# A change to a kernel

A Trainium2 kernel in raw Bass. Each change is traced through the code before it is run; then its result is given, and at the end why.

## The inputs

From the reference program:

~~~python
kernel_name = 'mk_xattn_ffn_d1_seqx_r4_57a114'
~~~

The reference program's inputs, by name, type and shape:

~~~text
x: float32 [2, 1024, 256]
ctx_1024: float32 [2, 77, 256]
mask_BxS2_if1: int32 [2, 77]
L0_xattn_W: float32 [256, 256]
L0_xattn_diagonal: float32 [256]
L0_ffn_in_proj_w: float32 [768, 256]
L0_ffn_in_proj_b: float32 [768]
L0_ffn_out_proj_w: float32 [256, 256]
L0_ffn_out_proj_b: float32 [256]
L0_ffn_ln1_g: float32 [256]
L0_ffn_ln1_b: float32 [256]
L0_ffn_ln2_g: float32 [256]
L0_ffn_ln2_b: float32 [256]
L0_ffn_wg: float32 [256, 8]
L0_ffn_w1: float32 [8, 256, 1024]
L0_ffn_b1: float32 [8, 1024]
L0_ffn_w2: float32 [8, 1024, 256]
L0_ffn_b2: float32 [8, 256]
~~~

## The kernel

This version passes the check below. Parts that the changes do not touch are left out, as marked.

~~~python
from contextlib import ExitStack
import concourse.bass as bass
from concourse import mybir
ALU = mybir.AluOpType
ACT = mybir.ActivationFunctionType
AX = mybir.AxisListType
F32 = mybir.dt.float32
BF16 = mybir.dt.bfloat16
I32 = mybir.dt.int32
P = 128
EPS = 1e-5
NEG = -10000.0
K, V, Q = 0, 1, 2
def block_kernel(nc, x, ctx_in, mask, w_x, diag, w_in, b_in, w_out, b_out, g1, be1, g2, be2,
                 wg, w1, b1, w2, b2, out, xdisp):
    L, N, D = x.shape
    S2 = ctx_in.shape[1]
    E, _, FF = w1.shape
    NJ = N // P
    T = L * NJ
    DC = D // P
    FT = FF // P
    H = 4
    HD = D // H
    CAP = L * N // E
    PW = L * D
    DW = 2 * D + 2
    GATE, TOK = 2 * D, 2 * D + 1
    NTOK = 2 * L * N
    TA0 = NJ - 2
    assert L == 2 and NJ == E and DC == 2 and FT == 8 and NJ % 2 == 0 and CAP == 2 * P
    with ExitStack() as ctx:
        def sb(name, shape, dt=F32):
            return ctx.enter_context(nc.sbuf_tensor(name, shape, dt))
        def sem(name):
            return ctx.enter_context(nc.semaphore(name))
        def bank(name):
            return ctx.enter_context(nc.psum_tensor(name, [P, 512], F32))
        x_sb = sb("x_sb", [P, NJ * PW])
        disp = sb("disp", [P, T, DW])
# ... lines 41 to 111 left out
        WW = 2 * DC * FF
# ... lines 113 to 123 left out
        before = sb("before", [P, P], BF16)
# ... lines 125 to 128 left out
        xeT = w1T[:, :, :].rearrange("p (b c) n -> p b c n", b=4)
        base = x_sb
        disp_f = disp[:, :, :].rearrange("p t w -> p (t w)")
        zo, zt = disp_f[:, 0:NJ * PW], disp_f[:, NJ * PW:2 * NJ * PW]
        TA, TB, WA, WB, AC, BQ, BV, BK = [bank(n) for n in
                                          ("tpA", "tpB", "w1tA", "w1tB", "w12acc", "psQ", "psVQ", "psKV")]
        xeT_banks, ye_banks, b12_banks = (TA, TB, AC), (BV, BK, BQ), (WA, WB)
        s_xl0, s_xl1, s_xlr = sem("x0_loaded"), sem("x1_loaded"), sem("xrest_loaded")
        s_wx, s_ctx, s_win, s_wo = sem("wx_loaded"), sem("ctx_loaded"), sem("win_loaded"), sem("wo_loaded")
        s_small, s_rows, s_b2 = sem("small_loaded"), sem("rows_loaded"), sem("b2_loaded")
        s_w1 = [sem("w1_loaded0"), sem("w1_loaded1")]
        s_w2 = [sem("w2_loaded0"), sem("w2_loaded1")]
        s_const, s_ident0, s_ident, s_tri, s_zero = sem("const_ready"), sem("ident_zeroed"), sem("ident_ready"), sem("tri_ready"), sem("zero_ready")
        s_wxT, s_woT, s_winT, s_ctxT, s_b1T = [sem(n) for n in ("wxT_psum", "woT_psum", "winT_psum", "ctxT_psum", "b1T_psum")]
        s_setT = sem("setup_transposes_copied")
        s_x2, s_x2n, s_dn, s_nm = sem("x2rep_psum"), sem("x2n_ready"), sem("b1T_ready"), sem("nmask_step")
        s_xn, s_xnTp, s_xnT = sem("xn_ready"), sem("xnT_psum"), sem("xnT_copied")
        s_x1p, s_x1 = sem("x1rep_psum"), sem("x1rep_ready")
        s_scp, s_shift, s_probs = sem("scores_psum"), sem("shifted_ready"), sem("probs_ready")
        s_prTp, s_prT, s_attp, s_xres = sem("probsT_psum"), sem("probsT_copied"), sem("attended_psum"), sem("xres_ready")
        s_h, s_hTp, s_hT, s_hd = sem("h_ready"), sem("hT_psum"), sem("hT_copied"), sem("hdiffT_ready")
        s_qp, s_kp, s_kvd, s_qv = sem("q_v_psum"), sem("k_v_diff_psum"), sem("k_v_diff_copied"), sem("q_v_biased")
        s_pd, s_pe2, s_o = sem("score_diff_ready"), sem("pair_exp_ready"), sem("o_ready")
        s_oTp, s_oT, s_prp = sem("oT_psum"), sem("oT_copied"), sem("projected_psum")
        s_r, s_y1 = sem("r_ready"), sem("y1_ready")
        s_y1Tp, s_y1T, s_lgp, s_lg = sem("y1T_psum"), sem("y1T_copied"), sem("logits_psum"), sem("logits_copied")
        s_wTp, s_wT = sem("w1T_psum"), sem("w1T_copied")
        s_w12p, s_w12, s_bp, s_b12 = sem("w12_psum"), sem("w12_copied"), sem("b12_step"), sem("b12_accumulated")
        s_hb, s_xb, s_y1c = sem("hb_ready"), sem("xb_ready"), sem("y1_kept")
        s_ln = {n: sem(f"ln_{n}_step") for n in "xhybz"}
        s_var = {n: sem(f"var_{n}_ready") for n in "xhybz"}
        s_ve = {n: sem(f"vareps_{n}_ready") for n in "xhybz"}
        s_rs = {n: sem(f"rstd_{n}_ready") for n in "xhybz"}
        s_att = sem("attention_step")
        s_g, s_gsh, s_gex, s_hot, s_pos = sem("router_step"), sem("gate_shifted"), sem("gate_exp"), sem("onehot_ready"), sem("positions_psum")
        s_slot = sem("slots_ready")
        s_zn, s_zw, s_based, s_bst = [sem(n) for n in ("zn_ready", "zw_ready", "base_ready", "base_stored")]
        s_b12p = sem("b12_psum")
        s_b12r = sem("b12_ready")
        s_zd, s_scat, s_xe = sem("dispatch_zeroed"), sem("scattered"), [sem(f"xe_loaded{e}") for e in range(E)]
        s_xeTp, s_xeT, s_yep, s_ye = sem("xeT_psum"), sem("xeT_copied"), sem("ye_psum"), sem("ye_ready")
        s_z, s_nmr, s_zh, s_zg, s_zo, s_out = sem("z_step"), sem("nmr_ready"), sem("z_normed"), sem("zg_ready"), sem("out_rows_ready"), sem("out_stored")
        x_t = x.rearrange("l (j p) d -> p l j d", p=P)
        x_v = x_sb[:, :].rearrange("p (j l d) -> p l j d", l=L, d=D)
        xe_rows = xdisp.rearrange("(e s p) d -> p e s d", s=2, p=P)
        out_rows = out.rearrange("l n d -> (l n) d")
        block = ctx.enter_context(nc.Block())
        def pair(t, j):
            return t[:, bass.ds(j * PW, PW)].rearrange("p (l d) -> p l d", l=L)
        def both(t):
            return t.rearrange("p (l d) -> p l d", l=L)
        @block.sync
        def _(sp):
            for l in range(L):
                sp.dma_start(x_v[:, l, 0:1, :], x_t[:, l, 0:1, :]).then_inc(s_xl0, 16)
            sp.dma_start(w_raw[:, :, :], w_x.rearrange("(c p) d -> p c d", p=P)).then_inc(s_wx, 16)
            sp.dma_start(ctx_sb[:, :, :], ctx_in.rearrange("l s d -> s l d")).then_inc(s_ctx, 16)
            for l in range(L):
                sp.dma_start(x_v[:, l, 1:2, :], x_t[:, l, 1:2, :]).then_inc(s_xl1, 16)
            sp.dma_start(win_raw[:, :, :], w_in.rearrange("(c p) d -> p c d", p=P)).then_inc(s_win, 16)
            sp.dma_start(wo_raw[:, :, :], w_out.rearrange("(c p) d -> p c d", p=P)).then_inc(s_wo, 16)
            sp.dma_start(w1_sb[:, 0, :, :], w1[0].rearrange("(c p) f -> p c f", p=P)).then_inc(s_w1[0], 16)
            sp.dma_start(w2_sb[:, 0, :, :], w2[0].rearrange("(t p) d -> p t d", p=P)).then_inc(s_w2[0], 16)
            for n, v in (("bq", b_in[0:D]), ("bv", b_in[2 * D:3 * D]), ("bo", b_out), ("g1", g1), ("be1", be1), ("g2", g2), ("be2", be2)):
                sp.dma_start(rows[n][:, :], v.partition_broadcast(P)).then_inc(s_rows, 16)
            for l in range(L):
                sp.dma_start(x_v[:, l, 2:NJ, :], x_t[:, l, 2:NJ, :]).then_inc(s_xlr, 16)
            sp.dma_start(w1_sb[:, 1, :, :], w1[1].rearrange("(c p) f -> p c f", p=P)).then_inc(s_w1[1], 16)
            sp.dma_start(w2_sb[:, 1, :, :], w2[1].rearrange("(t p) d -> p t d", p=P)).then_inc(s_w2[1], 16)
            sp.wait_ge(s_zero, 1)
            for q in range(4):
                sp.dma_start(xdisp[q * CAP * 2:(q + 1) * CAP * 2].rearrange("(p r) d -> p (r d)", p=P), zero[:, :]).then_inc(s_zd, 16)
            sp.wait_ge(s_zd, 16 * 4)
            sp.dma_start(b12, b2.rearrange("(a e) d -> a (e d)", a=1)).then_inc(s_b2, 16)
            out_t = out.rearrange("l (j p) d -> p l j d", p=P)
            with sp.Fori(1, NJ // 2) as i:
                for par in range(2):
                    e = i * 2 + par
                    sp.wait_ge(s_w12p, e - 1)
                    sp.dma_start(w1_sb[:, par, :, :], w1[bass.ds(e, 1)].rearrange("e (c p) f -> p (e c) f", p=P)).then_inc(s_w1[par], 16)
                    sp.wait_ge(s_b12, e - 1)
                    sp.dma_start(w2_sb[:, par, :, :], w2[bass.ds(e, 1)].rearrange("e (t p) d -> p (e t) d", p=P)).then_inc(s_w2[par], 16)
                    sp.wait_ge(s_based, e - 1)
                    sp.dma_start(out_t[:, :, bass.ds(e - 2, 1), :].rearrange("p l j d -> p (l j) d"), pair(base, e - 2)).then_inc(s_bst, 16)
            for j in range(NJ - 2, NJ):
                sp.wait_ge(s_based, j + 1)
                sp.dma_start(out_t[:, :, j], pair(base, j)).then_inc(s_bst, 16)
            sp.wait_ge(s_scat, 16 * T)
            sp.wait_ge(s_w12p, E)
            sp.wait_ge(s_b12, E)
            for e in range(E):
                sp.dma_start(slots[:, e, :, :], xe_rows[:, e]).then_inc(s_xe[e], 16)
            sp.wait_ge(s_out, 16 * 2 * E)
        @block.gpsimd
        def _(pool):
            pool.memset(ident[:, :], 0.0).then_inc(s_ident0, 1)
            pool.wait_ge(s_ident0, 1)
            pool.affine_select(out=ident[:, :], in_=ident[:, :], compare_op=ALU.not_equal, fill=1.0, base=0,
                               pattern=[[-1, P]], channel_multiplier=1).then_inc(s_ident, 1)
            pool.memset(epst[:, :], EPS).then_inc(s_const, 1)
            pool.memset(mhalf[:, :], -0.5).then_inc(s_const, 1)
            pool.wait_ge(s_const, 2)
            def rstd(n, j):
                pool.wait_ge(s_var[n], j + 1)
                if n == "z" and j:
                    pool.wait_ge(s_rs[n], j)
                var, dst = (mvz[:, j, :, 1], rsz[:, j, :]) if n == "z" else (mv[n][:, :, 1], rs[n][:, :])
                pool.tensor_tensor(ve[n][:, :], var, epst[:, :], ALU.add).then_inc(s_ve[n], 1)
                pool.wait_ge(s_ve[n], j + 1)
                pool.tensor_tensor(dst, ve[n][:, :], mhalf[:, :], ALU.pow).then_inc(s_rs[n], 1)
            def constants():
                pool.memset(ones[:, :], 1.0).then_inc(s_const, 1)
                pool.memset(onesb[:, :], 1.0).then_inc(s_zw, 1)
                pool.memset(before[:, :], 1.0).then_inc(s_tri, 1)
                pool.wait_ge(s_tri, 1)
                pool.affine_select(out=before[:, :], in_=before[:, :], compare_op=ALU.is_gt, fill=0.0, base=0,
                                   pattern=[[1, P]], channel_multiplier=-1).then_inc(s_const, 1)
                for e in range(E):
                    pool.memset(rev[:, e:e + 1], float(E - e)).then_inc(s_const, 1)
                for t in range(T):
                    pool.memset(tokrow[:, t:t + 1], float(t * P - NTOK)).then_inc(s_const, 1)
            def scatter(t):
                pool.indirect_dma_start(out=xdisp, out_offset=bass.IndirectOffsetOnAxis(ap=slot[:, t:t + 1], axis=0),
                                        in_=disp[:, t, :], in_offset=None,
                                        bounds_check=E * CAP - 1, oob_is_err=False).then_inc(s_scat, 16)
            def without_expert(j):
                pool.wait_ge(s_zn, j - 1)
                pool.tensor_tensor(both(zw[:, :]), both(zn[:, :]), rows["g2"][:, :].unsqueeze(1).broadcast_to([P, L, D]), ALU.mult).then_inc(s_zw, 1)
                pool.wait_ge(s_zw, j)
                pool.tensor_tensor(pair(base, j - 2), both(zw[:, :]),
                                   disp_lj[:, bass.ds(j - 2, 1), :, D:2 * D].rearrange("p j l d -> p (j l) d"), ALU.add).then_inc(s_based, 1)
            def step(j, par, cross, proj, ahead):
                if ahead:
                    rstd("x", j + 1)
                if proj:
                    rstd("y", j - 2)
                    rstd("b", j - 2)
                if cross:
                    rstd("h", j)
                    pool.wait_ge(s_xres, j * L + L)
                    pool.tensor_tensor(disp_lj[:, bass.ds(j, 1), :, D:2 * D].rearrange("p j l d -> p (j l) d"), both(xres[:, :]),
                                       rows["be2"][:, :].unsqueeze(1).broadcast_to([P, L, D]), ALU.add).then_inc(s_xb, 1)
                    pool.wait_ge(s_h, j + 1)
                    pool.tensor_tensor(both(hb[:, par, :]), both(h_sb[:, par % 2, :]), rows["bo"][:, :].unsqueeze(1).broadcast_to([P, L, D]), ALU.add).then_inc(s_hb, 1)
                if proj:
                    without_expert(j)
            rstd("x", 0)
            constants()
            pool.wait_ge(s_rows, 16 * 7)
            step(0, 0, True, False, True)
            pool.wait_ge(s_setT, 3)
            pool.wait_ge(s_wT, 1)
            pool.wait_ge(s_lg, 1)
            pool.wait_ge(s_y1T, 1)
            pool.memset(zero, 0.0).then_inc(s_zero, 1)
            step(1, 1, True, False, True)
            with pool.Fori(1, NJ // 2 - 1) as i:
                for par in range(2):
                    step(i * 2 + par, par, True, True, True)
            step(NJ - 2, 0, True, True, True)
            step(NJ - 1, 1, True, True, False)
            pool.wait_ge(s_zd, 16 * 4)
            pool.wait_ge(s_y1c, NJ - 2)
            pool.wait_ge(s_slot, 1)
# ... lines 293 to 307 left out
            for e in range(E):
# ... lines 309 to 311 left out
                if e == 0:
                    pool.wait_ge(s_bst, 16 * NJ)
                for s in range(2):
                    c = (e * 2 + s) * D
                    pool.indirect_dma_start(out=out_rows, out_offset=bass.IndirectOffsetOnAxis(ap=toki[:, e, s:s + 1], axis=0),
                                            in_=zo[:, c:c + D], in_offset=None,
                                            bounds_check=L * N - 1, oob_is_err=False).then_inc(s_out, 16)
        @block.scalar
        def _(act):
# ... lines 321 to 324 left out
            def copy(dst, src, done):
                act.activation(dst, src, ACT.Copy).then_inc(done, 1)
# ... lines 327 to 334 left out
            for n, b in enumerate((BQ, BV, BK)):
                copy(winT[:, :, n * D:(n + 1) * D], b[:, :].rearrange("p (c o) -> p c o", c=DC), (s_wT, s_setT, s_lg)[n])
            act.wait_ge(s_woT, 1)
            copy(woT[:, :, :].rearrange("p c o -> p (c o)"), TA[:, :], s_y1T)
            def w1T_copy(j, k):
                act.wait_ge(s_wTp, j * 4 + (k + 1))
                b = (WA, WB)[k % 2]
                copy(w1T[:, 2 * k:2 * k + 2, :].rearrange("p t d -> p (t d)"), b[:, :], s_wT)
            def w12_copy(e):
                act.wait_ge(s_w12p, e + 1)
                copy(w12[:, bass.ds(e * (DC * D), DC * D)], AC[:, :], s_w12)
            def gates(n, a, b):
                act.wait_ge(s_gsh, n)
                act.activation(gex[:, a:b, :], gsh[:, a:b, :], ACT.Exp).then_inc(s_gex, 1)
            def hT_copy(j):
                act.wait_ge(s_hTp, j)
                copy(hT[:, :, :].rearrange("p c n -> p (c n)"), TA[:, :], s_hT)
            def oT_copy(j, b=TA):
                act.wait_ge(s_oTp, j - 1)
                copy(oT[:, :, :].rearrange("p c n -> p (c n)"), b[:, :], s_oT)
            def kvd_copy(j):
                act.wait_ge(s_kp, j)
                copy(kvd[:, :], BK[:, :], s_kvd)
            def pair_exp(j):
                act.wait_ge(s_pd, j)
                act.activation(pe2[:, :, :], dm[:, :, :], ACT.Exp, scale=HD ** -0.5).then_inc(s_pe2, 1)
            def y1_copies(j, par):
                act.wait_ge(s_y1Tp, j - 1)
                copy(y1T[:, :, :].rearrange("p c n -> p (c n)"), TA[:, :], s_y1T)
                copy(disp_lj[:, bass.ds(j - 2, 1), :, 0:D].rearrange("p j l d -> p (j l) d"), both(y1[:, par, :]), s_y1c)
            def xnT_copy(j):
                act.wait_ge(s_xnTp, j + 1)
                copy(xnT[:, :, :].rearrange("p c n -> p (c n)"), TB[:, :], s_xnT)
            def x1T_relu(j):
                act.wait_ge(s_x1p, j + 1)
                act.activation(x1T[:, :, :].rearrange("p c n -> p (c n)"), TB[:, :], ACT.Relu).then_inc(s_x1, 1)
            def scores_exp(j):
                act.wait_ge(s_shift, j + 1)
                for l in range(L):
                    last = act.activation(probs[:, l, :], shifted[:, l, :], ACT.Exp, scale=-1.0,
                                          bias=nmax[:, l:l + 1], accum_out=esum[:, l:l + 1])
                last.then_inc(s_probs, 1)
            def probsT_copy(j):
                act.wait_ge(s_prTp, j + 1)
                copy(probsT[:, :], TB[0:S2, 256:512], s_prT)
# ... lines 380 to 394 left out
            with act.Fori(1, NJ // 2) as i:
                for par in range(2):
                    j = i * 2 + par
                    w1T_copy(j - 1, 0)
                    pair_exp(j - 1)
                    w1T_copy(j - 1, 1)
                    hT_copy(j)
                    xnT_copy(j)
                    oT_copy(j)
                    x1T_relu(j)
                    kvd_copy(j)
                    w1T_copy(j - 1, 2)
                    w1T_copy(j - 1, 3)
                    scores_exp(j)
                    probsT_copy(j)
                    y1_copies(j, par)
                    w12_copy(j - 1)
            w1T_copy(E - 1, 0)
            pair_exp(NJ - 1)
            w1T_copy(E - 1, 1)
            hT_copy(NJ)
            gates(1, 0, TA0)
            kvd_copy(NJ)
            oT_copy(NJ)
            w1T_copy(E - 1, 2)
            pair_exp(NJ)
            w1T_copy(E - 1, 3)
            oT_copy(NJ + 1, BQ)
            y1_copies(NJ, 0)
            w12_copy(E - 1)
            y1_copies(NJ + 1, 1)
            gates(2, TA0, T)
            def z_norm(e):
                act.wait_ge(s_nmr, e + 1)
                for s in range(2):
                    c = (e * 2 + s) * D
                    last = act.activation(zo[:, c:c + D], zt[:, c:c + D], ACT.Identity, scale=rsz[:, e, s:s + 1], bias=nmr[:, e, s:s + 1])
                last.then_inc(s_zh, 1)
            for e in range(E + 2):
                if e < E:
                    act.wait_ge(s_xeTp, e + 1)
                    copy(xeT[:, e % 4, :, :].rearrange("p c n -> p (c n)"), xeT_banks[e % 3][:, :], s_xeT)
                if e >= 2:
                    z_norm(e - 2)
        @block.vector
        def _(dve):
            def norm_stats(n, src, j, steps, at, rstd=True):
                for l in range(L):
                    dve.bn_stats(st[n][:, l, :], src[:, l, :]).then_inc(s_ln[n], 1)
                dve.wait_ge(s_ln[n], j * steps + (at + L))
                dve.tensor_copy(counts[:, :], st[n][:, :, 0])
                for l in range(L):
                    last = dve.bn_aggr(mv[n][:, l, :], st[n][:, l, :])
                last.then_inc(s_var[n], 1)
                if rstd:
                    dve.wait_ge(s_rs[n], j + 1)
            def normed(n, dst, src, l):
                return dve.tensor_scalar(dst, src, mv[n][:, l, 0:1], rs[n][:, l:l + 1], ALU.subtract, ALU.mult)
            def cross_in(j):
                norm_stats("x", pair(x_sb, j), j, 2, 0)
                for l in range(L):
                    last = normed("x", xn[:, l * D:(l + 1) * D], x_sb[:, bass.ds(j * PW + l * D, D)], l)
                last.then_inc(s_xn, 1)
            def scores_shift(j):
                dve.wait_ge(s_nm, 1)
                dve.wait_ge(s_scp, j + 1)
                for l in range(L):
                    last = dve.tensor_tensor_reduce(out=shifted[:, l, :], in0=TB[:, l * S2:(l + 1) * S2], in1=nmask[:, l, :],
                                                    scale=1.0, scalar=3.0e38, op0=ALU.add, op1=ALU.min, accum_out=nmax[:, l:l + 1])
                last.then_inc(s_shift, 1)
            def cross_a(j):
                dve.wait_ge(s_probs, j + 1)
                dve.reciprocal(rsum[:, :], esum[:, :]).then_inc(s_ln["h"], 1)
                dve.wait_ge(s_attp, j + 1)
                if not isinstance(j, int) or j > 0:
                    dve.wait_ge(s_xb, j)
                dve.wait_ge(s_ln["h"], j * 3 + 1)
                for l in range(L):
                    dve.scalar_tensor_tensor(xres[:, l * D:(l + 1) * D], TB[:, l * D:(l + 1) * D], rsum[:, l:l + 1],
                                             x_sb[:, bass.ds(j * PW + l * D, D)], ALU.mult, ALU.add).then_inc(s_xres, 1)
                dve.wait_ge(s_xres, j * L + L)
                norm_stats("h", both(xres[:, :]), j, 3, 1, False)
            def cross_b(j, par):
                dve.wait_ge(s_rs["h"], j + 1)
                if not isinstance(j, int) or j > 1:
                    dve.wait_ge(s_hb, j - 1)
                for l in range(L):
                    last = normed("h", h_sb[:, par, l * D:(l + 1) * D], xres[:, l * D:(l + 1) * D], l)
                last.then_inc(s_h, 1)
            def diff(j):
                dve.wait_ge(s_hT, j)
                dve.tensor_tensor(hdT[:, :, :], hT[:, :, 0:P], hT[:, :, P:2 * P], ALU.subtract).then_inc(s_hd, 1)
            NATT = 10
            def attention_bias(j):
                dve.wait_ge(s_qp, j)
                dve.tensor_tensor(qb[:, 0:D], BQ[:, 0:D], rows["bq"][:, :], ALU.add).then_inc(s_att, 1)
                dve.tensor_tensor(qb[:, D:2 * D], BV[:, D:2 * D], rows["bq"][:, :], ALU.add).then_inc(s_att, 1)
                dve.tensor_tensor(v1b[:, :], BV[:, 0:D], rows["bv"][:, :], ALU.add).then_inc(s_qv, 1)
            def attention_a(j):
                base = (j - 1) * NATT
                dve.wait_ge(s_kvd, j)
                dve.wait_ge(s_att, base + 2)
                dve.tensor_tensor(both(prod[:, :]), both(qb[:, :]), kvd[:, 0:D].unsqueeze(1).broadcast_to([P, L, D]), ALU.mult).then_inc(s_att, 1)
                dve.wait_ge(s_att, base + 3)
                dve.tensor_reduce(dsc[:, :], prod[:, :].rearrange("p (g d) -> p g d", d=HD), AX.X, ALU.add).then_inc(s_att, 1)
                dve.wait_ge(s_att, base + 4)
                dve.tensor_scalar(dm[:, 0, :], dsc[:, :], 0.0, None, ALU.min).then_inc(s_att, 1)
                dve.tensor_scalar(dm[:, 1, :], dsc[:, :], -1.0, 0.0, ALU.mult, ALU.min).then_inc(s_pd, 1)
            def attention_b(j):
                base = (j - 1) * NATT
                dve.wait_ge(s_pe2, j)
                dve.tensor_tensor(psum2[:, :], pe2[:, 0, :], pe2[:, 1, :], ALU.add).then_inc(s_att, 1)
                dve.wait_ge(s_att, base + 6)
                dve.reciprocal(prec[:, :], psum2[:, :]).then_inc(s_att, 1)
                dve.wait_ge(s_att, base + 7)
                dve.tensor_tensor(pr[:, :], pe2[:, 0, :], prec[:, :], ALU.mult).then_inc(s_att, 1)
                dve.wait_ge(s_att, base + 8)
                for l in range(L):
                    dve.tensor_tensor(prod[:, l * D:(l + 1) * D].rearrange("p (h d) -> p h d", d=HD),
                                             kvd[:, D:2 * D].rearrange("p (h d) -> p h d", d=HD),
                                             pr[:, l * H:(l + 1) * H].unsqueeze(2).broadcast_to([P, H, HD]), ALU.mult).then_inc(s_att, 1)
                dve.wait_ge(s_att, base + 10)
                if not isinstance(j, int) or j > 1:
                    dve.wait_ge(s_oTp, j - 1)
                for l in range(L):
                    dve.tensor_tensor(o_sb[:, l * D:(l + 1) * D], prod[:, l * D:(l + 1) * D], v1b[:, :], ALU.add).then_inc(s_o, 1)
            def project_a(j, par, b=TA):
                dve.wait_ge(s_prp, j - 1)
                dve.wait_ge(s_hb, j - 1)
                dve.tensor_tensor(r_sb[:, :], b[:, :], hb[:, par, :], ALU.add).then_inc(s_r, 1)
                dve.wait_ge(s_r, j - 1)
                norm_stats("y", both(r_sb[:, :]), j - 2, 4, 0, False)
            def project_b(j, par):
                dve.wait_ge(s_var["y"], j - 1)
# ... lines 529 to 537 left out
                dve.wait_ge(s_y1, j - 1)
                norm_stats("b", both(y1[:, par, :]), j - 2, 2, 0, False)
            def base_norm(j, par):
                dve.wait_ge(s_rs["b"], j - 1)
                if not isinstance(j, int) or j > 2:
                    dve.wait_ge(s_zw, j - 1)
                for l in range(L):
                    last = normed("b", zn[:, l * D:(l + 1) * D], y1[:, par, l * D:(l + 1) * D], l)
                last.then_inc(s_zn, 1)
            def logits_copy(j):
                dve.wait_ge(s_lgp, j - 1)
                dve.tensor_copy(logits[:, :, bass.ds(j - 2, 1), :].rearrange("p l j e -> p (l j) e"),
                                BK[:, 0:L * E].rearrange("p (l e) -> p l e", l=L)).then_inc(s_lg, 1)
            def bias_sum(e, loaded, par):
# ... lines 552 to 562 left out
                dve.tensor_tensor(odd, odd, b12t[:, :], ALU.add).then_inc(s_b12, 1)
            def step(j, loaded, par, last=False):
                diff(j)
                if not last:
# ... lines 567 to 613 left out
            def then(ins):
                n[0] += 1
                ins.then_inc(s_g, 1)
                dve.wait_ge(s_g, n[0])
            def choose(k, a, b):
                lg = logits[:, :, :, :].rearrange("p l j e -> p (l j) e")[:, a:b, :]
                wide = lambda t: t.unsqueeze(2).broadcast_to([P, b - a, E])
                revb = rev[:, :].unsqueeze(1).broadcast_to([P, b - a, E])
                dve.wait_ge(s_lg, (NJ - 1, NJ + 1)[k - 1])
                then(dve.tensor_reduce(gmax[:, a:b], lg, AX.X, ALU.max))
                then(dve.tensor_tensor(ismax[:, a:b, :], lg, wide(gmax[:, a:b]), ALU.is_ge))
                dve.tensor_tensor(gsh[:, a:b, :], lg, wide(gmax[:, a:b]), ALU.subtract).then_inc(s_gsh, 1)
                then(dve.tensor_tensor(rank[:, a:b, :], ismax[:, a:b, :], revb, ALU.mult))
                then(dve.tensor_reduce(first[:, a:b], rank[:, a:b, :], AX.X, ALU.max))
                dve.tensor_tensor(hot[:, a:b, :], revb, wide(first[:, a:b]), ALU.is_equal).then_inc(s_hot, 1)
            def route(k, a, b):
# ... lines 630 to 637 left out
                then(dve.tensor_reduce(loc[:, a:b], posh[:, a:b, :], AX.X, ALU.add))
                dve.tensor_scalar(over[:, a:b], loc[:, a:b], float(CAP), float(2 * E * CAP), ALU.is_ge, ALU.mult).then_inc(s_g, 1)
                n[0] += 1
                then(dve.scalar_tensor_tensor(slotf[:, a:b], first[:, a:b], -float(CAP), loc[:, a:b], ALU.mult, ALU.add))
                dve.scalar_tensor_tensor(slot[:, a:b], slotf[:, a:b], float(E * CAP), over[:, a:b], ALU.add, ALU.add).then_inc(s_slot, 1)
            diff(NJ)
            dve.wait_ge(s_const, 2 + 2 + E + T)
# ... lines 645 to 651 left out
            project_a(NJ + 1, 1, BQ)
            base_norm(NJ, 0)
            logits_copy(NJ)
            project_b(NJ + 1, 1)
            logits_copy(NJ + 1)
            choose(2, TA0, T)
            route(2, TA0, T)
            base_norm(NJ + 1, 1)
            bias_sum(E - 1, NJ // 2 * 16, 1)
            dve.wait_ge(s_b2, 16)
            for k in range(4):
                dve.wait_ge(s_b12p, k + 1)
                dve.tensor_tensor(b12[:, k * 512:(k + 1) * 512], b12_banks[k % 2][0:1, :], b12[:, k * 512:(k + 1) * 512], ALU.add).then_inc(s_b12r, 1)
            def expert_sum(e):
                dve.wait_ge(s_yep, e + 1)
                dve.tensor_scalar(toki[:, e, :], slots[:, e, :, TOK], float(NTOK), None, ALU.add).then_inc(s_z, 1)
                for s in range(2):
                    c = (e * 2 + s) * D
                    dve.scalar_tensor_tensor(zt[:, c:c + D], ye_banks[e % 3][:, s * D:(s + 1) * D], slots[:, e, s, GATE:GATE + 1],
                                             slots[:, e, s, 0:D], ALU.mult, ALU.add).then_inc(s_z, 1)
                dve.wait_ge(s_z, e * 3 + 3)
                for s in range(2):
                    c = (e * 2 + s) * D
                    dve.bn_stats(st["z"][:, s, :], zt[:, c:c + D]).then_inc(s_ln["z"], 1)
                dve.wait_ge(s_ln["z"], e * 2 + 2)
                for s in range(2):
                    last = dve.bn_aggr(mvz[:, e, s, :], st["z"][:, s, :])
                last.then_inc(s_var["z"], 1)
            def minus_mean_rstd(e):
                dve.wait_ge(s_var["z"], e + 1)
                dve.wait_ge(s_rs["z"], e + 1)
                dve.scalar_tensor_tensor(nmr[:, e, :], mvz[:, e, :, 0], -1.0, rsz[:, e, :], ALU.mult, ALU.mult).then_inc(s_nmr, 1)
            def expert_out(e):
                zs = both(zo[:, e * 2 * D:(e + 1) * 2 * D])
                dve.wait_ge(s_zh, e + 1)
                dve.tensor_tensor(zs, zs, rows["g2"][:, :].unsqueeze(1).broadcast_to([P, 2, D]), ALU.mult).then_inc(s_zg, 1)
                dve.wait_ge(s_zg, e + 1)
                dve.tensor_tensor(zs, zs, slots[:, e, :, D:2 * D], ALU.add).then_inc(s_zo, 1)
            for e in range(E + 2):
                if e < E:
                    expert_sum(e)
                if e >= 2:
                    expert_out(e - 2)
                if 1 <= e <= E:
                    minus_mean_rstd(e - 1)
        @block.tensor
        def _(pe):
            pe.wait_ge(s_ident, 1)
            pe.wait_ge(s_wx, 16)
            for c in range(DC):
                for h in range(DC):
                    last = pe.transpose(TB[:, c * D + h * P:c * D + (h + 1) * P], w_raw[:, h, c * P:(c + 1) * P], ident[:, :])
            last.then_inc(s_wxT, 1)
            pe.wait_ge(s_ctx, 16)
            for c in range(DC):
                for l in range(L):
                    last = pe.transpose(WA[:, (c * L + l) * S2:(c * L + l + 1) * S2], ctx_sb[:, l, c * P:(c + 1) * P], ident[0:S2, 0:S2])
            last.then_inc(s_ctxT, 1)
            pe.wait_ge(s_small, 64)
            for t in range(FT):
                last = pe.transpose(AC[:, t * E:(t + 1) * E], b1_sb[:, t * P:(t + 1) * P], ident[0:E, 0:E])
            pe.transpose(AC[:, FT * E:FT * E + DC], diag_sb[:, :], ident[0:DC, 0:DC]).then_inc(s_b1T, 1)
            pe.wait_ge(s_setT, 2)
            for h in range(DC):
                for c in range(DC):
                    last = pe.matmul(WB[:, h * L * S2:(h + 1) * L * S2], wT[:, c, h * P:(h + 1) * P], ctxT[:, c, :], start=(c == 0), stop=(c == DC - 1))
            last.then_inc(s_x2, 1)
            pe.wait_ge(s_win, 16)
            for n, b in enumerate((BQ, BV, BK)):
                for c in range(DC):
                    for a in range(DC):
                        o = ((n + 1) % 3) * DC + a
                        last = pe.transpose(b[:, c * D + a * P:c * D + (a + 1) * P], win_raw[:, o, c * P:(c + 1) * P], ident[:, :])
                last.then_inc(s_winT, 1)
            pe.wait_ge(s_wo, 16)
            for c in range(DC):
                for a in range(DC):
# ... lines 729 to 731 left out
            pe.wait_ge(s_setT, 3)
            pe.wait_ge(s_wT, 1)
            pe.wait_ge(s_y1T, 1)
            pe.wait_ge(s_lg, 1)
            pe.wait_ge(s_dn, 1)
            pe.wait_ge(s_w12, 1)
            def w1_transpose(e, k, par):
                b = (WA, WB)[k % 2]
                pe.wait_ge(s_wT, e * 4 + (k if k >= 2 else 1))
                for a in range(2):
                    for c in range(DC):
                        last = pe.transpose(b[:, a * D + c * P:a * D + (c + 1) * P], w1_sb[:, par, c, (2 * k + a) * P:(2 * k + a + 1) * P], ident[:, :])
                last.then_inc(s_wTp, 1)
            def w12_part(c, t0, t1, par):
                for t in range(t0, t1):
                    last = pe.matmul(AC[:, c * D:(c + 1) * D], w1T[:, t, c * P:(c + 1) * P], w2_sb[:, par, t, :], start=(t == 0), stop=(t == FT - 1))
                return last
            def w12_begin(e, loaded, par):
                pe.wait_ge(s_w2[par], loaded)
                pe.wait_ge(s_w12, e + 1)
                pe.wait_ge(s_wT, e * 4 + 2)
                w12_part(0, 0, 2, par)
            def transposes(b, src):
                for c in range(DC):
                    for l in range(L):
                        last = pe.transpose(b[:, (c * L + l) * P:(c * L + l + 1) * P], src[:, l * D + c * P:l * D + (c + 1) * P], ident[:, :])
                return last
            def query_value(j):
                pe.wait_ge(s_hT, j)
                if not isinstance(j, int) or j > 1:
                    pe.wait_ge(s_qv, j - 1)
                for c in range(DC):
                    pe.matmul(BQ[:, 0:D], hT[:, c, 0:P], winT[:, c, Q * D:(Q + 1) * D], start=(c == 0), stop=(c == DC - 1))
                for c in range(DC):
                    last = pe.matmul(BV[:, :], hT[:, c, P:2 * P], winT[:, c, V * D:(Q + 1) * D], start=(c == 0), stop=(c == DC - 1))
                last.then_inc(s_qp, 1)
            def key_value_diff(j):
                pe.wait_ge(s_hd, j)
                if not isinstance(j, int) or j > 1:
                    pe.wait_ge(s_kvd, j - 1)
                    pe.wait_ge(s_lg, j - 1)
                for c in range(DC):
                    last = pe.matmul(BK[:, :], hdT[:, c, :], winT[:, c, K * D:(V + 1) * D], start=(c == 0), stop=(c == DC - 1))
                last.then_inc(s_kp, 1)
            def out_projection(j, b=TA):
                pe.wait_ge(s_oT, j - 1)
                for l in range(L):
                    for c in range(DC):
                        last = pe.matmul(b[:, l * D:(l + 1) * D], oT[:, c, l * P:(l + 1) * P], woT[:, c, :], start=(c == 0), stop=(c == DC - 1))
                last.then_inc(s_prp, 1)
            def y1_transposes(j, par):
                pe.wait_ge(s_y1, j - 1)
                transposes(TA, y1[:, par, :]).then_inc(s_y1Tp, 1)
            def router_logits(j):
                pe.wait_ge(s_y1T, j)
                for l in range(L):
                    for c in range(DC):
                        last = pe.matmul(BK[:, l * E:(l + 1) * E], y1T[:, c, l * P:(l + 1) * P], wg_sb[:, c, :], start=(c == 0), stop=(c == DC - 1))
                last.then_inc(s_lgp, 1)
            def xn_transposes(j):
                pe.wait_ge(s_xn, j + 1)
                if not isinstance(j, int) or j > 0:
                    pe.wait_ge(s_xres, j * L)
                transposes(TB, xn[:, :]).then_inc(s_xnTp, 1)
            def x1_rep(j):
                pe.wait_ge(s_xnT, j + 1)
                for h in range(DC):
                    for c in range(DC):
                        last = pe.matmul(TB[:, h * L * P:(h + 1) * L * P], wT[:, c, h * P:(h + 1) * P], xnT[:, c, :], start=(c == 0), stop=(c == DC - 1))
                last.then_inc(s_x1p, 1)
            def scores(j):
                pe.wait_ge(s_x1, j + 1)
                for l in range(L):
                    for c in range(DC):
                        last = pe.matmul(TB[:, l * S2:(l + 1) * S2], x1T[:, c, l * P:(l + 1) * P], x2n[:, c, l * S2:(l + 1) * S2], start=(c == 0), stop=(c == DC - 1))
                last.then_inc(s_scp, 1)
            def probs_transposes(j):
                pe.wait_ge(s_probs, j + 1)
                for l in range(L):
                    last = pe.transpose(TB[0:S2, 256 + l * P:256 + (l + 1) * P], probs[:, l, :], ident[:, :])
                last.then_inc(s_prTp, 1)
            def attended(j):
                pe.wait_ge(s_prT, j + 1)
                for l in range(L):
                    last = pe.matmul(TB[:, l * D:(l + 1) * D], probsT[:, l * P:(l + 1) * P], ctx_sb[:, l, :], start=True, stop=True)
                last.then_inc(s_attp, 1)
            def h_transposes(j, par):
                pe.wait_ge(s_h, j)
                if not isinstance(j, int) or j > 1:
                    pe.wait_ge(s_y1T, j - 1)
                transposes(TA, h_sb[:, 1 - par, :]).then_inc(s_hTp, 1)
            def o_transposes(j, b=TA):
                pe.wait_ge(s_o, j * L - L)
                transposes(b, o_sb[:, :]).then_inc(s_oTp, 1)
            def step(j, loaded, par):
                e = j - 1
                b = 1 - par
                pe.wait_ge(s_w1[b], loaded)
                w1_transpose(e, 0, b)
                w1_transpose(e, 1, b)
                w12_begin(e, loaded, b)
                h_transposes(j, par)
                xn_transposes(j)
                query_value(j)
                o_transposes(j)
                x1_rep(j)
                key_value_diff(j)
                out_projection(j)
                w1_transpose(e, 2, b)
                w1_transpose(e, 3, b)
                w12_part(0, 2, 4, b)
                scores(j)
                pe.wait_ge(s_wT, e * 4 + 5)
                w12_part(0, 4, 8, b)
                probs_transposes(j)
                w12_part(1, 0, 4, b)
                attended(j)
                y1_transposes(j, par)
                w12_part(1, 4, 8, b).then_inc(s_w12p, 1)
                pe.wait_ge(s_kvd, j)
                router_logits(j)
            def places(k, a, b):
                pe.wait_ge(s_hot, k)
                if k == 1:
                    pe.wait_ge(s_xres, NJ * L)
                    pe.matmul(TB[:, T * E:T * E + 1], before[:, :], onesb[:, 0:1], start=True, stop=True)
                pe.matmul(TB[:, a * E:b * E], before[:, :], hot[:, a:b, :].rearrange("p t e -> p (t e)"), start=True, stop=False)
                for t in range(b - 1):
                    f = max(t + 1, a)
                    last = pe.matmul(TB[:, f * E:b * E].rearrange("p (t e) -> p t e", e=E), onesb[:, :],
                                     hot[:, t:t + 1, :].broadcast_to([P, b - f, E]), start=False, stop=(t == b - 2))
                last.then_inc(s_pos, 1)
            xn_transposes(0)
            pe.wait_ge(s_w1[0], 16)
            w1_transpose(0, 0, 0)
            x1_rep(0)
            w1_transpose(0, 1, 0)
            scores(0)
            w12_begin(0, 16, 0)
            probs_transposes(0)
            w1_transpose(0, 2, 0)
            attended(0)
            w1_transpose(0, 3, 0)
            w12_part(0, 2, 4, 0)
            xn_transposes(1)
            pe.wait_ge(s_wT, 5)
            w12_part(0, 4, 6, 0)
            x1_rep(1)
            w12_part(0, 6, 8, 0)
            h_transposes(1, 1)
            scores(1)
            query_value(1)
            key_value_diff(1)
            probs_transposes(1)
            w12_part(1, 0, 2, 0)
            attended(1)
            w12_part(1, 2, 8, 0).then_inc(s_w12p, 1)
            with pe.Fori(1, NJ // 2) as i:
                for par in range(2):
                    step(i * 2 + par, i * 16 + par * 16, par)
            pe.wait_ge(s_w1[1], NJ // 2 * 16)
            w1_transpose(E - 1, 0, 1)
            w1_transpose(E - 1, 1, 1)
            w12_begin(E - 1, NJ // 2 * 16, 1)
            h_transposes(NJ, 0)
            query_value(NJ)
            places(1, 0, TA0)
            key_value_diff(NJ)
            o_transposes(NJ)
            w1_transpose(E - 1, 2, 1)
            out_projection(NJ)
            w1_transpose(E - 1, 3, 1)
            w12_part(0, 2, 4, 1)
            pe.wait_ge(s_wT, E * 4 + 1)
            w12_part(0, 4, 8, 1)
            pe.wait_ge(s_qv, NJ)
            o_transposes(NJ + 1, BQ)
            w12_part(1, 0, 2, 1)
            out_projection(NJ + 1, BQ)
            y1_transposes(NJ, 0)
            w12_part(1, 2, 4, 1)
            pe.wait_ge(s_kvd, NJ)
            router_logits(NJ)
            w12_part(1, 4, 8, 1).then_inc(s_w12p, 1)
            y1_transposes(NJ + 1, 1)
            pe.wait_ge(s_lg, NJ)
            router_logits(NJ + 1)
            places(2, TA0, T)
            pe.wait_ge(s_b12, E)
            for k in range(4):
                if k >= 2:
                    pe.wait_ge(s_b12r, k - 1)
                b = b12_banks[k % 2]
                pe.matmul(b[0:1, :], ones[:, 0:1], b12p[:, k * 512:(k + 1) * 512], start=True, stop=True).then_inc(s_b12p, 1)
            def slots_transposed(e):
                pe.wait_ge(s_xe[e], 16)
                if e >= 3:
                    pe.wait_ge(s_xeT, e - 2)
                for c in range(DC):
                    for s in range(2):
                        last = pe.transpose(xeT_banks[e % 3][:, (c * 2 + s) * P:(c * 2 + s + 1) * P],
                                            slots[:, e, s, c * P:(c + 1) * P], ident[:, :])
                last.then_inc(s_xeTp, 1)
            pe.wait_ge(s_slot, 2)
            pe.wait_ge(s_w12, E + 1)
            pe.wait_ge(s_lg, NJ + 1)
            pe.wait_ge(s_r, NJ)
            slots_transposed(0)
            slots_transposed(1)
            for e in range(E):
                if e + 2 < E:
                    slots_transposed(e + 2)
                pe.wait_ge(s_xeT, e + 1)
                if e >= 3:
                    pe.wait_ge(s_z, (e - 2) * 3)
                if e % 2 == 0:
                    pe.wait_ge(s_b12r, e // 2 + 1)
                for s in range(2):
                    ye = ye_banks[e % 3][:, s * D:(s + 1) * D]
                    pe.matmul(ye, ones[0:1, :], b12[:, e * D:(e + 1) * D], start=True, stop=False)
                    for c in range(DC):
                        last = pe.matmul(ye, xeT[:, e % 4, c, s * P:(s + 1) * P],
                                         w12[:, (e * DC + c) * D:(e * DC + c + 1) * D], start=False, stop=(c == DC - 1))
                last.then_inc(s_yep, 1)
_INS = ["x", "ctx_1024", "mask_BxS2_if1", "L0_xattn_W", "L0_xattn_diagonal", "L0_ffn_in_proj_w", "L0_ffn_in_proj_b",
        "L0_ffn_out_proj_w", "L0_ffn_out_proj_b", "L0_ffn_ln1_g", "L0_ffn_ln1_b", "L0_ffn_ln2_g", "L0_ffn_ln2_b",
        "L0_ffn_wg", "L0_ffn_w1", "L0_ffn_b1", "L0_ffn_w2", "L0_ffn_b2"]
def kernel(**inputs):
    import numpy as np
    import concourse.bacc as bacc
    from concourse.bass_utils import run_bass_kernel_spmd as run
    nc = bacc.Bacc("TRN2", target_bir_lowering=False, num_devices=1)
    arrays, args = {}, []
    for name in _INS:
        a = np.ascontiguousarray(inputs[name])
        arrays["in_" + name] = a
        args.append(nc.dram_tensor("in_" + name, a.shape, mybir.dt.from_np(a.dtype), kind="ExternalInput").ap())
    shape = inputs["x"].shape
    args.append(nc.dram_tensor("out_x", shape, F32, kind="ExternalOutput").ap())
    args.append(nc.dram_tensor("slot_rows", [shape[0] * shape[1], 2 * shape[2] + 2], F32, kind="Internal").ap())
    block_kernel(nc, *args)
    r = run(nc, [arrays], core_ids=[0])
    return r.results[0]["out_x"]
~~~

## The check

Each version is built for the chip and then run in the instruction-level simulator with its race detector on. The run must end, and the outputs must be finite and agree with the reference within bounds. A version can fail by a data race, a semaphore race, a deadlock, NaN or inf, wrong values, a read of memory that it has not written, or a refusal by the build. The simulator fills memory that was never written with NaN and refuses most reads of bytes that still belong to an earlier tile. The race detector takes semaphore waits and drains, with what follows from them, as order. Queue order serves between TensorE's matmuls and transposes, except in the row-tile case below; on another engine it does not order a compute instruction's write after an earlier compute instruction's read, whatever the distance. It also counts as data races, when nothing orders them, two engines on one PSUM bank and 32-partition quadrant, reads included; two matmuls from different row tiles of one tiling mode into one bank and quadrant; and two Pool instructions in which different Q7 cores both read or both write the same 16 partitions, the cores being counted from each operand's start partition. A wait on an engine's compute instruction covers its earlier compute instructions. Most reads of SBUF or PSUM bytes last written under another tensor's name are refused, padding included.

## Change 1, to the kernel above

~~~diff
--- before.py
+++ after.py
@@ -165,7 +165,7 @@
         s_zn, s_zw, s_based, s_bst = [sem(n) for n in ("zn_ready", "zw_ready", "base_ready", "base_stored")]
         s_b12p = sem("b12_psum")
         s_b12r = sem("b12_ready")
-        s_zd, s_scat, s_xe = sem("dispatch_zeroed"), sem("scattered"), [sem(f"xe_loaded{e}") for e in range(E)]
+        s_zd, s_scat, s_xe = sem("dispatch_zeroed"), [sem("first_tiles_scattered"), sem("last_tiles_scattered")], [sem(f"xe_loaded{e}") for e in range(E)]
         s_xeTp, s_xeT, s_yep, s_ye = sem("xeT_psum"), sem("xeT_copied"), sem("ye_psum"), sem("ye_ready")
         s_z, s_nmr, s_zh, s_zg, s_zo, s_out = sem("z_step"), sem("nmr_ready"), sem("z_normed"), sem("zg_ready"), sem("out_rows_ready"), sem("out_stored")
         x_t = x.rearrange("l (j p) d -> p l j d", p=P)
@@ -210,14 +210,16 @@
                     sp.dma_start(w2_sb[:, par, :, :], w2[bass.ds(e, 1)].rearrange("e (t p) d -> p (e t) d", p=P)).then_inc(s_w2[par], 16)
                     sp.wait_ge(s_based, e - 1)
                     sp.dma_start(out_t[:, :, bass.ds(e - 2, 1), :].rearrange("p l j d -> p (l j) d"), pair(base, e - 2)).then_inc(s_bst, 16)
-            for j in range(NJ - 2, NJ):
-                sp.wait_ge(s_based, j + 1)
-                sp.dma_start(out_t[:, :, j], pair(base, j)).then_inc(s_bst, 16)
-            sp.wait_ge(s_scat, 16 * T)
+            sp.wait_ge(s_based, NJ - 1)
+            sp.dma_start(out_t[:, :, NJ - 2], pair(base, NJ - 2)).then_inc(s_bst, 16)
+            sp.wait_ge(s_scat[0], 16 * (T - 2))
+            sp.wait_ge(s_scat[1], 16 * 2)
             sp.wait_ge(s_w12p, E)
             sp.wait_ge(s_b12, E)
             for e in range(E):
                 sp.dma_start(slots[:, e, :, :], xe_rows[:, e]).then_inc(s_xe[e], 16)
+            sp.wait_ge(s_based, NJ)
+            sp.dma_start(out_t[:, :, NJ - 1], pair(base, NJ - 1)).then_inc(s_bst, 16)
             sp.wait_ge(s_out, 16 * 2 * E)
         @block.gpsimd
         def _(pool):
@@ -250,7 +252,7 @@
             def scatter(t):
                 pool.indirect_dma_start(out=xdisp, out_offset=bass.IndirectOffsetOnAxis(ap=slot[:, t:t + 1], axis=0),
                                         in_=disp[:, t, :], in_offset=None,
-                                        bounds_check=E * CAP - 1, oob_is_err=False).then_inc(s_scat, 16)
+                                        bounds_check=E * CAP - 1, oob_is_err=False).then_inc(s_scat[t >= T - 2], 16)
             def without_expert(j):
                 pool.wait_ge(s_zn, j - 1)
                 pool.tensor_tensor(both(zw[:, :]), both(zn[:, :]), rows["g2"][:, :].unsqueeze(1).broadcast_to([P, L, D]), ALU.mult).then_inc(s_zw, 1)
@@ -430,12 +432,12 @@
                     c = (e * 2 + s) * D
                     last = act.activation(zo[:, c:c + D], zt[:, c:c + D], ACT.Identity, scale=rsz[:, e, s:s + 1], bias=nmr[:, e, s:s + 1])
                 last.then_inc(s_zh, 1)
-            for e in range(E + 2):
+            for e in range(E + 3):
                 if e < E:
                     act.wait_ge(s_xeTp, e + 1)
                     copy(xeT[:, e % 4, :, :].rearrange("p c n -> p (c n)"), xeT_banks[e % 3][:, :], s_xeT)
-                if e >= 2:
-                    z_norm(e - 2)
+                if e >= 3:
+                    z_norm(e - 3)
         @block.vector
         def _(dve):
             def norm_stats(n, src, j, steps, at, rstd=True):
@@ -687,6 +689,7 @@
                 dve.tensor_tensor(zs, zs, rows["g2"][:, :].unsqueeze(1).broadcast_to([P, 2, D]), ALU.mult).then_inc(s_zg, 1)
                 dve.wait_ge(s_zg, e + 1)
                 dve.tensor_tensor(zs, zs, slots[:, e, :, D:2 * D], ALU.add).then_inc(s_zo, 1)
+            dve.wait_ge(s_based, NJ)
             for e in range(E + 2):
                 if e < E:
                     expert_sum(e)
@@ -832,6 +835,8 @@
                 w12_begin(e, loaded, b)
                 h_transposes(j, par)
                 xn_transposes(j)
+                pe.wait_ge(s_wT, e * 4 + 3)
+                w12_part(0, 2, 4, b)
                 query_value(j)
                 o_transposes(j)
                 x1_rep(j)
@@ -839,7 +844,6 @@
                 out_projection(j)
                 w1_transpose(e, 2, b)
                 w1_transpose(e, 3, b)
-                w12_part(0, 2, 4, b)
                 scores(j)
                 pe.wait_ge(s_wT, e * 4 + 5)
                 w12_part(0, 4, 8, b)
@@ -894,6 +898,8 @@
             w1_transpose(E - 1, 1, 1)
             w12_begin(E - 1, NJ // 2 * 16, 1)
             h_transposes(NJ, 0)
+            pe.wait_ge(s_wT, (E - 1) * 4 + 3)
+            w12_part(0, 2, 4, 1)
             query_value(NJ)
             places(1, 0, TA0)
             key_value_diff(NJ)
@@ -901,7 +907,6 @@
             w1_transpose(E - 1, 2, 1)
             out_projection(NJ)
             w1_transpose(E - 1, 3, 1)
-            w12_part(0, 2, 4, 1)
             pe.wait_ge(s_wT, E * 4 + 1)
             w12_part(0, 4, 8, 1)
             pe.wait_ge(s_qv, NJ)
@@ -917,6 +922,7 @@
             pe.wait_ge(s_lg, NJ)
             router_logits(NJ + 1)
             places(2, TA0, T)
+            pe.wait_ge(s_scat[0], 16 * (T - 2))
             pe.wait_ge(s_b12, E)
             for k in range(4):
                 if k >= 2:
@@ -936,11 +942,11 @@
             pe.wait_ge(s_w12, E + 1)
             pe.wait_ge(s_lg, NJ + 1)
             pe.wait_ge(s_r, NJ)
-            slots_transposed(0)
-            slots_transposed(1)
+            for e in range(3):
+                slots_transposed(e)
             for e in range(E):
-                if e + 2 < E:
-                    slots_transposed(e + 2)
+                if e + 3 < E:
+                    slots_transposed(e + 3)
                 pe.wait_ge(s_xeT, e + 1)
                 if e >= 3:
                     pe.wait_ge(s_z, (e - 2) * 3)
~~~

### Trace

1. The hunks, in order.
- `s_scat` becomes a list of two semaphores.
- Sync queue: the store of base tile NJ-1 moves behind the eight `slots` loads, and the wait on `s_scat` splits into `16 * (T - 2)` and `16 * 2`.
- `scatter(t)` increments `s_scat[t >= T - 2]`.
- ScalarE tail: the loop runs to E+3 and `z_norm` lags by three (`zo`, `zt`, `nmr`, `rsz`).
- VectorE: `wait_ge(s_based, NJ)` stands before the expert loop.
- TensorE `step` and tail: `w12_part(0, 2, 4)` moves before `query_value`, behind a wait on `s_wT` (bank AC, `w1T`, `w2_sb`).
- TensorE: a wait on `s_scat[0]` stands before the b12 matmuls.
- TensorE: `slots_transposed` runs three ahead (banks TA, TB, AC; `xeT`).

2. Sizes. `b12[:, k * 512:(k + 1) * 512]` for k<4 gives E*D = 2048. DC = 2 gives D = 256, so E = NJ = 8, T = 16, TA0 = 6 and PW = 512. `slots` rows hold 514 floats, and `xeT` has four slots.

3. `s_scat` counts. t = 0..13 raise the first semaphore to 14*16 = 224; t = 14, 15 raise the second to 32. The waits ask 224 and 32, the full totals. The Trainium skill (DMA page) warns that when several DMAs in flight share a semaphore, an intermediate value does not say which has landed; only totals are awaited here. A bool index into a Python list is legal. The scatter calls are in left-out lines (293 to 307); the old wait for `16 * T` fixes their number at T.

4. Sync queue. Inside the loop e = 2..7 stores tiles 0..5, then comes tile 6 after `s_based` 7, then tile 7 after `s_based` 8: eight stores, `s_bst` = 128 = `16 * NJ`. Pool still awaits that before its indirect stores into `out`, so the DRAM writes to `out` stay ordered. Does the later store block anything? Ahead of it stand waits on scatters, `s_w12p` 8 and `s_b12` 8, none of which needs `s_bst`. No cycle.

5. What did `s_based` NJ protect by standing before the loads? Pool's last `without_expert(NJ + 1)` reads `disp_lj[..., D:2 * D]`, and `zt` and `zo` are views of `disp`. Formerly the chain s_based → slots load → `s_xe` → transposes → `s_yep` ordered that read before the `zt` write. Now VectorE waits on `s_based` 8 itself before `expert_sum(0)`. ScalarE writes `zo` only after `s_nmr`, which VectorE raises later. The scatters' reads of `disp` still precede through both `s_scat` waits and `s_xe`. Ordered.

6. Could the earlier loads hit a live `slots` alias? Its declaration is in left-out lines. The retained waits are `s_w12p` 8 (TensorE past all w1/w2 reads) and `s_b12` 8. VectorE issues `bias_sum(E - 1, ...)` after `base_norm(NJ + 1, 1)`, so `s_b12` 8 covers all its earlier instructions. The accesses of Pool's last `without_expert(NJ + 1)`, among them its reads of `zn`, `zw` and `disp`, lose cover, and no printed line places `slots` there. Those loads do not touch `x_sb` in any printed line either, from which tile 7 is stored.

7. VectorE wait and deadlock. `s_based` 8 needs Pool's `without_expert(NJ + 1)`, which needs `s_zn` 8 from `base_norm(NJ + 1, 1)`. That is earlier on VectorE than the new wait. Its place in Pool's queue is left out. Pool's wait for `s_bst` 128 at e == 0 already requires the eighth `s_based`.

8. TensorE wait for `s_scat[0]` 224. The scatters need `s_slot` 2, so `route(2, ...)`, so `s_pos` 2. `places(2, TA0, T)` is issued just before the wait. They also need the `disp` copies: `y1_copies(NJ + 1, 1)` awaits `s_y1Tp` from a transpose issued earlier. `gates(2)` awaits `s_gsh` from `choose(2)`, also before VectorE's b12 waits. Nothing printed makes the first fourteen scatters depend on b12. No cycle closes.

9. Moved `w12_part(0, 2, 4)`. `s_wT` starts with one count, from the n = 0 `winT` copy; `w1T_copy(e, k)` then raises it to 4e+k+2. For k = 1 that is 4e+3, and the new wait asks `e * 4 + 3`. For e = 1 it is 7, for e = 6 it is 27, for the tail `(E - 1) * 4 + 3` = 31. Tiles t = 2, 3 of `w1T` are exactly what k = 1 writes. `w2_sb` was awaited in `w12_begin`. The order of accumulation in AC columns 0:256 stays t = 0..7, and no other start falls in AC between.

10. Does that wait hang? ScalarE runs `w1T_copy(j - 1, 0)`, `pair_exp(j - 1)`, `w1T_copy(j - 1, 1)`, `hT_copy(j)`. The next TensorE call, `query_value(j)`, awaits `s_hT` j, which follows the k = 1 copy on ScalarE's queue. The new wait is thus no stricter than the one directly behind it; `xn_transposes(j)` still precedes both. In the tail `hT_copy(NJ)` likewise follows `w1T_copy(E - 1, 1)`. The later parts keep their wait for 4e+5.

11. Transposes three ahead: banks. Before the first, `s_slot` 2 frees TB of the position reads, `s_w12` 9 frees AC after `w12_copy(E - 1)`, and `router_logits(NJ + 1)` awaited `s_y1T` 9, so TA is read out. Transposing e = 2 into AC up front is covered. In the loop, `slots_transposed(e + 3)` takes bank e%3 and awaits `s_xeT` (e+3)-2 = e+1, the copy of e out of that bank. At e = 0, transpose 3 into TA awaits 1; at e = 4, transpose 7 into TB awaits 5. Right.

12. `xeT` slots: copy 4 writes slot 0, last read by the matmuls of e = 0. Transpose 4 is issued in trip 1, after those matmuls; the Trainium skill (TensorE page) states matmuls complete in program order, and ScalarE awaits `s_xeTp` 5. In trip 4, transpose 7 follows the matmuls of e = 3, which used slot 3, the slot copy 7 overwrites. The margin is exactly one trip and sufficient; five ahead would break it.

13. ScalarE lag: trips 0..10; `z_norm(0)` falls at trip 3 and `z_norm(7)` at trip 10: eight increments of `s_zh`. VectorE trip 2 needs `s_zh` 1, so copy 3 first, so transpose 3, issued in TensorE trip 0 after `s_xeT` 1. That holds. VectorE trip e generally needs copy e+1, from transpose e+1, issued in TensorE trip e-2, which needs only `s_xeT` e-1 and `s_z` (e-4)*3. All are earlier than VectorE trip e. `z_norm(e - 2)` needs `minus_mean_rstd(e - 2)`, done in VectorE trip e-1. At the end VectorE trip 9 awaits `s_zh` 8 from `z_norm(7)`, whose `s_nmr` 8 came in trip 8. No cycle.

14. Output banks: ye(e) for e >= 3 awaits `s_z` (e-2)*3, that is `expert_sum(e - 3)` having read bank e%3. This is unchanged, and running transposes earlier does not touch BV, BK or BQ.

15. Weighing. No fault was found in the printed lines. The riskiest new access is copy e+4 into `xeT[e % 4]`, closed by `act.wait_ge(s_xeTp, e + 1)` behind a transpose issued after the old slot's matmuls. Next is the `zt` write over `disp`, closed by `dve.wait_ge(s_based, NJ)`. The residue is the left-out Pool order and the `slots` alias. The forecast is a pass.

Verdict before the run: it passes the check (chance of passing: 86 in 100).

### Result

The version passed the check.

## Why change 1 passed

A near version failed with a data race:

~~~text
RaceCondition: Single-core race (core 0)
WRITE(disp) without proper synchronization with prior op READ(disp) which is Pool instruction #150, but this WRITE is only synchronized with Pool instructions through #138.
Prior Instruction I-464 :  PL TensorTensor wait:S[zw_ready]>=9 out=[dt.float32@x_sb_set+3584:[[4096, 128], [1, 512]]] in=[dt.float32@zw_set:[[512, 128], [1, 512]], dt.float32@disp_set+3854:[[8224, 128], [4112, 2], [1, 256]]] op=AluOpType.add  update:S[base_ready]++1
[cut]
~~~

From that version to this one:

~~~diff
--- before.py
+++ after.py
@@ -690,4 +690,5 @@
                 dve.wait_ge(s_zg, e + 1)
                 dve.tensor_tensor(zs, zs, slots[:, e, :, D:2 * D], ALU.add).then_inc(s_zo, 1)
+            dve.wait_ge(s_based, NJ)
             for e in range(E + 2):
                 if e < E:
~~~

The easiest break was VectorE's first `zt` write. `zt` is `disp_f[:, NJ * PW:2 * NJ * PW]`, elements 4096 to 8191 of `disp`. Pool's last `without_expert(NJ + 1)` reads tile 7 at element 7*514 + 256 = 3854, 256 elements for each of two `l`, with step 4112: 3854 to 4109 and 7966 to 8221. Expert 0 writes 4096 to 4607, so 4096 to 4109 are shared.

Before the change, Sync waited for `s_based` 8 before the `slots` loads, and those loads led through `s_xe`, the transposes and `s_yep` to that write. The change moves this wait behind the loads, so `dve.wait_ge(s_based, NJ)` must supply the order. ScalarE's later `zo` writes follow through `s_nmr`.

The near version lacks only that line. Its message names the read I-464: `disp_set+3854`, output `x_sb_set+3584` (7*512), `zw_ready` >= 9, raising `base_ready`. That is the tile-7 add. The write knew Pool only through #138, short of #150. The writer is cut from the message; likely it is the `zt` write of `expert_sum(0)`.

The rule comes from the check and message: a write after another engine's read needs semaphore order. The Trainium skill agrees that engines run unsynchronized.

On a chip. No chip run of this version is shown, and a pass in the simulator leaves that open.

The trace in hindsight. The forecast was right. Step 5 decided it: it found the lost chain and the line that replaces it, though it did not work out the overlapping elements.

Step 13 is false in "needs only `s_xeT` e-1 and `s_z` (e-4)*3". Transpose e+1 opens TensorE trip e-2, so the last `s_z` wait ahead of it is trip e-3's, (e-5)*3. That is weaker, so the finding holds.

Step 12 is false in "five ahead would break it" as a limit: four ahead already lets copy e+4 run before the matmuls of e, in the same `xeT` slot.

Steps 3, 6, 7 and 8 lean on left-out lines. The pass settles for the checker the `slots` alias doubt of step 6 and Pool's order in steps 7 and 8.

To carry over. When a DMA or store wait is moved behind loads that later work depends on, list every buffer reuse that the wait ordered through those loads, views of one tensor included, and check that each writer still waits for the last reader.
